# A change to a kernel

A Trainium2 kernel in Tile for eight cores. Each change is traced through the code before it is run; then its result is given, and at the end why.

## The inputs

From the reference program:

~~~python
kernel_name = 'mk_sandwich_d2_jaxref_r8_ad774d'
~~~

The reference program's inputs, by name, type and shape, before any split over the cores:

~~~text
L0_attn_hidden_states: bfloat16 [8, 256, 256]
L0_attn_w_qkv: bfloat16 [256, 768]
L0_attn_b_qkv: bfloat16 [768]
L0_attn_w_proj: bfloat16 [256, 256]
L0_attn_b_proj: bfloat16 [256]
L0_ffn_router_w: bfloat16 [256, 64]
L0_ffn_router_bias: bfloat16 [64]
L0_ffn_wg: bfloat16 [64, 256, 64]
L0_ffn_wu: bfloat16 [64, 256, 64]
L0_ffn_wd: bfloat16 [64, 64, 256]
L0_ffn_swg: bfloat16 [2, 256, 256]
L0_ffn_swu: bfloat16 [2, 256, 256]
L0_ffn_swd: bfloat16 [2, 256, 256]
L1_attn_W_in: bfloat16 [9248, 256]
L1_attn_conv_w: bfloat16 [512, 1, 4]
L1_attn_conv_b: bfloat16 [512]
L1_attn_A_log: bfloat16 [32]
L1_attn_D_param: bfloat16 [512]
L1_attn_dt_bias: bfloat16 [32]
L1_attn_W_out: bfloat16 [256, 512]
L1_ffn_W0: bfloat16 [1024, 256]
L1_ffn_bias0: bfloat16 [1024]
L1_ffn_W1: bfloat16 [256, 1024]
L1_ffn_bias1: bfloat16 [256]
~~~

## The kernel

This version passes the check below. Lines that stand in the diff are not repeated here, as marked.

~~~python
import math
import numpy as np
import ml_dtypes
from concourse import mybir
import concourse.bass as bass
BF = mybir.dt.bfloat16
F32 = mybir.dt.float32
ACTF = mybir.ActivationFunctionType
ALU = mybir.AluOpType
AX = mybir.AxisListType
def input_shard_spec():
    return {"L0_attn_hidden_states": (("core_a", "core_b", "hbm"), None, None)}
def _consts():
    bf = ml_dtypes.bfloat16
# ... lines 15 to 47 stand in the diff
        return bass.AP(tensor=ap1d.tensor, offset=ap1d.offset, ap=[[0, 128], [1, n]])
    from contextlib import ExitStack
    with ExitStack() as es:
        wp = es.enter_context(tc.tile_pool(name="wp", bufs=1))
# ... lines 52 to 90 stand in the diff
        nc.sync.dma_start(out=swu[:], in_=ins["L0_ffn_swu"].rearrange("s (p k) f -> p s k f", k=2))
        swd = wp.tile([128, 4, 256], BF, name="swd")
        nc.sync.dma_start(out=swd[:], in_=ins["L0_ffn_swd"].rearrange("s (m p) d -> p (s m) d", p=128))
# ... lines 94 to 110 stand in the diff
        cw = wp.tile([128, 512, 4], BF, name="cw", tag="ev", bufs=2)
# ... lines 112 to 121 stand in the diff
        wvT = wp.tile([128, 2, 512], BF, name="wvT")
        nc.sync.dma_start_transpose(out=wvT[:], in_=Win[0:512, :])
        wgtT = wp.tile([128, 2, 512], BF, name="wgtT")
        nc.sync.dma_start_transpose(out=wgtT[:], in_=Win[512:1024, :])
        wdtT = wp.tile([128, 2, 32], BF, name="wdtT")
        nc.sync.dma_start_transpose(out=wdtT[:], in_=Win[9216:9248, :])
        wBT, wCT = [], []
        for c in range(4):
            a = wp.tile([128, 2, 1024], BF, name=f"wBT{c}")
            nc.sync.dma_start_transpose(out=a[:], in_=Win[1024 + 1024 * c:2048 + 1024 * c, :])
            b = wp.tile([128, 2, 1024], BF, name=f"wCT{c}")
# ... lines 133 to 168 stand in the diff
            rs = sm.tile([128, 1], F32, name="rs", tag="rs", bufs=4)
            G.tensor_tensor(rs[:], ve[:], mhalf[:], op=ALU.pow)
            return rs
        def stats(src):
            st = sm.tile([128, 6], F32, name="st", tag="st", bufs=4)
            V.bn_stats(out=st[:], in_=src)
            mv = sm.tile([128, 2], F32, name="mv", tag="mv", bufs=4)
            V.bn_aggr(out=mv[:], in_=st[:])
            return mv, rstd(mv)
        def norm(src, dst):
            mv, rs = stats(src)
            V.tensor_scalar(dst, src, mv[:, 0:1], rs[:], op0=ALU.subtract, op1=ALU.mult)
        def post(y, xold, name):
            mv, rs = stats(y)
            tmp = sp.tile([128, 256], F32, name="lnt", tag="lnt")
            V.tensor_scalar(tmp[:], y, mv[:, 0:1], rs[:], op0=ALU.subtract, op1=ALU.mult)
# ... lines 185 to 192 stand in the diff
            o = ps[:, 0:128 * n].rearrange("p (k n) -> p k n", k=n)
            if eng is A:
                A.copy(dst, o)
            else:
# ... lines 197 to 211 stand in the diff
                        PE.matmul(o, w[:, k, 4 * m:4 * m + 4, :], xT[:, k, :], start=(k == 0), stop=False)
# ... lines 213 to 219 stand in the diff
            A.copy(va[:, t, :, 0:16], ps[:, 0:256].rearrange("p (h d) -> p h d", h=16))
            yield
            mx = []
            for kt in range(t + 1):
                K = slice(128 * kt, 128 * kt + 128)
                nm = sm.tile([128, 4, 4], F32, name="nm", tag="nm")
                bks = [wk() for _ in range(4)]
                if kt == t:
                    for i in range(4):
                        PE.matmul(v4(bks[i]), ident, mask.rearrange("p (o n) -> p o n", o=1).broadcast_to([128, 4, 128]), start=True, stop=True)
                for m in range(4):
                    for i in range(4):
                        R = slice(32 * i, 32 * i + 32)
                        PE.matmul(bks[i][:, 128 * m:128 * m + 128], qT[R, m, T], kT[R, m, K], start=(kt != t), stop=True, skip_group_check=True)
                for i in range(4):
# ... lines 235 to 248 stand in the diff
            V.tensor_tensor(q2[:], qT[:, :, T], ps[:, 0:512].rearrange("p (a b) -> p a b", a=4), op=ALU.add)
            yield
            av = acc()
            PE.matmul(av[:, 0:272], ident, zer[:], start=True, stop=True, skip_group_check=True)
            for kt in range(t + 1):
                K = slice(128 * kt, 128 * kt + 128)
                bks = [wk() for _ in range(4)]
                if kt == t:
                    for i in range(4):
                        PE.matmul(v4(bks[i]), mask, ident.rearrange("p (o n) -> p o n", o=1).broadcast_to([128, 4, 128]), start=True, stop=True)
                for m in range(4):
                    for i in range(4):
                        R = slice(32 * i, 32 * i + 32)
                        PE.matmul(bks[i][:, 128 * m:128 * m + 128], kT[R, m, K], q2[R, m, :], start=(kt != t), stop=True, skip_group_check=True)
                for i in range(4):
                    p = rot.tile([128, 4, 128], BF, name="P", tag="P", bufs=7)
                    A.activation(p[:], v4(bks[i]), ACTF.Exp)
                    for m in range(4):
                        h = 4 * m + i
                        PE.matmul(av[:, 17 * h:17 * h + 17], p[:, m, :], va[:, kt, h, :], start=False, stop=True, skip_group_check=True)
                yield
            av3 = av[:, 0:272].rearrange("p (h d) -> p h d", h=16)
            ri = sm.tile([128, 16], F32, name="ri", tag="ri")
            V.reciprocal(ri[:], av3[:, :, 16])
# ... lines 273 to 281 stand in the diff
            X1[t] = post(y[:, 0:256], xb[t][:], "x1")
            yield
        def moe(t):
            x1 = X1[t]
            xn = sp.tile([128, 256], BF, name="xn2", tag="xn", bufs=3)
# ... lines 287 to 295 stand in the diff
            V.tensor_tensor(sel[:], lg[:, 0:64], rbias[:], op=ALU.add)
            m8 = sm.tile([128, 8], F32, name="m8", tag="m8")
            V.max(m8[:], sel[:])
            nmx = sm.tile([128, 1], F32, name="nmx", tag="nmx")
            V.tensor_reduce(nmx[:], lg[:, 0:64], axis=AX.X, op=ALU.max, negate=True)
            ee = sm.tile([128, 64], F32, name="ee", tag="ee")
            A.activation(ee[:], lg[:, 0:64], ACTF.Exp, bias=nmx[:])
            em = sm.tile([128, 64], F32, name="em", tag="em")
            ssum = sm.tile([128, 1], F32, name="ssum", tag="ssum")
# ... lines 305 to 355 stand in the diff
        mst = {}
        def mamba(t):
            x2 = X2[t]
# ... lines 359 to 368 stand in the diff
            PE.matmul(vps[:], onesrow, bB[:, 0:512], start=False, stop=True)
# ... lines 370 to 385 stand in the diff
            A.activation(e1[:], ab[:], ACTF.Exp, scale=-1.0)
            l1 = sm.tile([128, 32], F32, name="l1", tag="l1")
            A.activation(l1[:], e1[:], ACTF.Ln, bias=1.0)
            dt = sm.tile([128, 32], F32, name="dt", tag="dt")
            V.scalar_tensor_tensor(dt[:], dps[:, 0:32], 0.0, l1[:], op0=ALU.max, op1=ALU.add)
# ... lines 391 to 397 stand in the diff
            V.tensor_copy(cum[:], cps[:, 0:32])
            c3 = sp.tile([128, 128], BF, name="c3", tag="c3")
            G.memset(c3[:, 96:128], 0.0)
            V.tensor_copy(c3[:, 0:32], cum[:])
            r1 = sm.tile([128, 32], F32, name="r1", tag="r1")
            V.tensor_tensor(r1[:], cum[:], c3[:, 0:32], op=ALU.subtract)
# ... lines 404 to 410 stand in the diff
                vs = wp.tile([128, 512], BF, name="vs")
                V.tensor_tensor(vs[:].rearrange("p (h d) -> p h d", h=32), val[:].rearrange("p (h d) -> p h d", h=32), es0[:].rearrange("p (h o) -> p h o", o=1).broadcast_to([128, 32, 16]), op=ALU.mult)
                mst["vs"] = vs
            else:
                ec = sm.tile([128, 32], F32, name="ec", tag="ec")
                A.activation(ec[:], cum[:], ACTF.Exp)
            dv = sp.tile([128, 512], BF, name="dv", tag="w1k", bufs=4)
            G.tensor_tensor(dv[:], val[:], Dbc[:], op=ALU.mult)
            yield
            Y = acc()
            PE.matmul(Y[:], ident, dv[:], start=True, stop=True, skip_group_check=True)
# ... lines 422 to 468 stand in the diff
                V.tensor_tensor(yg[:], Y[:], gate[:], op=ALU.mult)
            else:
                y1 = sp.tile([128, 512], F32, name="y1", tag="y1", bufs=1)
                V.tensor_tensor(y1[:].rearrange("p (h d) -> p h d", h=32), Yo[:].rearrange("p (h d) -> p h d", h=32), ec[:].rearrange("p (h o) -> p h o", o=1).broadcast_to([128, 32, 16]), op=ALU.mult)
                y2 = sp.tile([128, 512], F32, name="y2", tag="y2", bufs=1)
# ... lines 474 to 482 stand in the diff
            yield
        every = [wp.tile([128, 8, 256], BF, name=f"every{t}", tag="ev", bufs=2) for t in range(2)]
        mine = wp.tile([128, 2, 256], BF, name="mine")
        def ffn(t):
            x3 = X3[t]
# ... lines 488 to 498 stand in the diff
                    for k in range(2):
                        PE.matmul(o, w0T[k][:, 128 * n:128 * n + 128], xT[:, k, :], start=(k == 0), stop=False)
                    PE.matmul(o, bB[:, 544 + 128 * n:544 + 128 * n + 128], onesrow, start=False, stop=True)
                hh = rot.tile([128, 4, 128], BF, name="hT", tag="P", bufs=7)
# ... lines 503 to 509 stand in the diff
            mv, rs = stats(y[:, 0:256])
            tmp = sp.tile([128, 256], F32, name="lnt", tag="lnt")
            V.tensor_scalar(tmp[:], y[:, 0:256], mv[:, 0:1], rs[:], op0=ALU.subtract, op1=ALU.mult)
            V.tensor_tensor(mine[:, t, :], tmp[:], x3[:], op=ALU.add)
            yield
        X1, X2, X3 = {}, {}, {}
        def run(g, n=1000):
# ... lines 517 to 556 stand in the diff
                cc.remote_dma_broadcast_einops(every[t][:], mine[:, t], remote_sem=s, repeat="R p f -> S p R f")
            for t, s in ((0, s0), (1, s1)):
                cc.wait_inc(s, 16, acquire=[every[t][:]])
        for t in range(2):
            nc.sync.dma_start(out=out[:, 128 * t:128 * t + 128, :].rearrange("r p f -> p r f"), in_=every[t][:])
~~~

## The check

Each version is built for the chip and then run in the instruction-level simulator with its race detector on. The run must end, and the outputs must be finite and agree with the reference within bounds. A version can fail by a data race, a semaphore race, a deadlock, NaN or inf, wrong values, a read of memory that it has not written, or a refusal by the build. The simulator fills memory that was never written with NaN and refuses most reads of bytes that still belong to an earlier tile. Tile gives a tile its slot at its first write; tiles of one tag take their slots in the order in which the code first writes them, while other ready work may be reordered; a deadlock over slots is found when the kernel is built. The race detector takes semaphore waits and drains, with what follows from them, as order. Queue order serves between TensorE's matmuls and transposes, except in the row-tile case below; on another engine it does not order a compute instruction's write after an earlier compute instruction's read, whatever the distance. It also counts as data races, when nothing orders them, two engines on one PSUM bank and 32-partition quadrant, reads included; two matmuls from different row tiles of one tiling mode into one bank and quadrant; and two Pool instructions in which different Q7 cores both read or both write the same 16 partitions, the cores being counted from each operand's start partition. A wait on an engine's compute instruction covers its earlier compute instructions. Most reads of SBUF or PSUM bytes last written under another tensor's name are refused, padding included.

## Change 1, to the kernel above

~~~diff
--- before.py
+++ after.py
@@ -15,33 +15,33 @@
     ident = np.eye(128, dtype=np.float32)
     q = np.arange(128)
     mask = np.where(q[None, :] <= q[:, None], 0.0, -1.0e30).astype(np.float32)
-    posrow = np.zeros((128, 256), np.float32)
-    posrow[0] = 1.0
-    posrow[1] = np.arange(256)
+    rows = np.zeros((2, 1280), np.float32)
+    rows[0, 0:256] = 1.0
+    rows[1, 0:256] = np.arange(256)
     slopes = np.float32([2.0 ** (-0.5 * (i + 1)) for i in range(16)])
-    browq = np.zeros((128, 512), np.float32)
-    browk = np.zeros((128, 512), np.float32)
     for h in range(16):
         r = slopes[h]
         for s in range(3):
             v = np.float32(np.asarray(r, bf))
-            browq[0, 32 * h + 17 + s] = v
+            rows[0, 256 + 32 * h + 17 + s] = v
             r = np.float32(r - v)
-            browk[1, 32 * h + 17 + s] = 1.0
-        browk[0, 32 * h + 16] = 1.0
+            rows[1, 768 + 32 * h + 17 + s] = 1.0
+        rows[0, 256 + 32 * h + 16] = 1.0
     eh = np.zeros((128, 32), np.float32)
     for s in range(3):
         for h in range(32):
             eh[32 * s + h, h] = 1.0
-    big = np.concatenate([ident, mask, posrow, browq, browk, eh], axis=1).astype(bf)
+    big = np.concatenate([ident, mask, eh], axis=1).astype(bf)
+    rows = rows.astype(bf)
     tri = (q[:, None] <= q[None, :]).astype(np.float32)
     tri2 = (q[:, None] > q[None, :]).astype(np.float32)
-    return big, np.concatenate([tri, tri2], axis=1).astype(np.float32)
+    return big, rows, np.concatenate([tri, tri2], axis=1).astype(np.float32)
 def kernel(tc, ins, outs):
     nc = tc.nc
     out = outs[0]
     PE, V, A, G = nc.tensor, nc.vector, nc.scalar, nc.gpsimd
-    cb_np, tri_np = _consts()
+    cb_np, row_np, tri_np = _consts()
+    row_d = nc.inline_tensor(row_np, name="kconst_row")
     cb_d = nc.inline_tensor(cb_np, name="kconst_bf")
     tri_d = nc.inline_tensor(tri_np, name="kconst_f32")
     def bcast(ap1d, n):
@@ -52,39 +52,57 @@
         sp = es.enter_context(tc.tile_pool(name="sp", bufs=2))
         sm = es.enter_context(tc.tile_pool(name="sm", bufs=2))
         rot = es.enter_context(tc.tile_pool(name="rot", bufs=4))
-        stg = es.enter_context(tc.tile_pool(name="stg", bufs=2))
         pw = es.enter_context(tc.tile_pool(name="pw", bufs=4, space=bass.MemoryType.PSUM))
-        pp = es.enter_context(tc.tile_pool(name="pp", bufs=2, space=bass.MemoryType.PSUM))
+        pp = es.enter_context(tc.tile_pool(name="pp", bufs=1, space=bass.MemoryType.PSUM))
         pa = es.enter_context(tc.tile_pool(name="pa", bufs=2, space=bass.MemoryType.PSUM))
         def wk(dt=F32):
             return pw.tile([128, 512 if dt == F32 else 1024], dt, name="wk", tag="wk")
-        def pk(dt=F32):
-            return pp.tile([128, 512 if dt == F32 else 1024], dt, name="pk", tag="pk")
+        def pk(t, dt=F32):
+            return pp.tile([128, 512 if dt == F32 else 1024], dt, name=f"pk{t}", tag=f"pk{t}")
         def acc():
             return pa.tile([128, 512], F32, name="acc", tag="acc")
         x_in = ins["L0_attn_hidden_states"]
-        xb = []
+        cst = wp.tile([128, 288], BF, name="cst")
+        rowc = wp.tile([128, 1280], BF, name="rowc")
+        bA = wp.tile([128, 1024], BF, name="bA")
+        wqkv = wp.tile([128, 2, 768], BF, name="wqkv")
+        va = wp.tile([128, 2, 16, 17], BF, name="va")
+        mhalf = wp.tile([128, 1], F32, name="mhalf")
+        bB = wp.tile([128, 1824], BF, name="bB")
+        zer = wp.tile([128, 272], BF, name="zer")
+        wqp = wp.tile([128, 2, 16, 32], BF, name="wqp", tag="at_wqp")
+        wkp = wp.tile([128, 2, 16, 32], BF, name="wkp", tag="at_wkp")
+        npads = [wp.tile([128, 512], BF, name=f"npad{t}") for t in range(2)]
+        xb = [wp.tile([128, 256], BF, name=f"xb{t}") for t in range(2)]
+        nc.sync.dma_start(out=xb[0][:], in_=x_in[0, 0:128, :])
+        nc.sync.dma_start(out=wqkv[:], in_=ins["L0_attn_w_qkv"].rearrange("(k p) n -> p k n", k=2))
+        G.memset(mhalf[:], -0.5)
+        G.memset(rowc[:], 0.0)
+        V.memset(wkp[:], 0.0)
+        G.memset(wqp[:], 0.0)
+        G.memset(bA[:], 0.0)
+        A.dma_start(out=cst[:], in_=cb_d[:, :])
+        nc.sync.dma_start(out=rowc[0:2, :], in_=row_d[:, :])
+        nc.sync.dma_start(out=bA[0:1, 0:768], in_=ins["L0_attn_b_qkv"].rearrange("(o n) -> o n", o=1))
+        A.dma_start(out=xb[1][:], in_=x_in[0, 128:256, :])
+        nc.sync.dma_start(out=bA[0:1, 768:1024], in_=ins["L0_attn_b_proj"].rearrange("(o n) -> o n", o=1))
+        A.preload_act_table_set("natural_log_exp_and_others")
+        G.memset(va[:], 1.0)
+        G.memset(zer[:], 0.0)
         for t in range(2):
-            xt = wp.tile([128, 256], BF, name=f"xb{t}")
-            nc.sync.dma_start(out=xt[:], in_=x_in[0, 128 * t:128 * t + 128, :])
-            xb.append(xt)
-        cst = wp.tile([128, cb_np.shape[1]], BF, name="cst")
-        nc.sync.dma_start(out=cst[:], in_=cb_d[:, :])
-        ident, mask, posrow = cst[:, 0:128], cst[:, 128:256], cst[:, 256:512]
-        browq, browk, eh = cst[:, 512:1024], cst[:, 1024:1536], cst[:, 1536:1568]
-        onesrow = cst[:, 256:384]
-        wqkv = wp.tile([128, 2, 768], BF, name="wqkv")
-        nc.sync.dma_start(out=wqkv[:], in_=ins["L0_attn_w_qkv"].rearrange("(k p) n -> p k n", k=2))
-        bA = wp.tile([128, 1024], BF, name="bA")
-        G.memset(bA[:], 0.0)
-        nc.sync.dma_start(out=bA[0:1, 0:768], in_=ins["L0_attn_b_qkv"].rearrange("(o n) -> o n", o=1))
-        nc.sync.dma_start(out=bA[0:1, 768:1024], in_=ins["L0_attn_b_proj"].rearrange("(o n) -> o n", o=1))
+            G.memset(npads[t][:], 0.0)
+        G.memset(bB[:], 0.0)
+        ident, mask, eh = cst[:, 0:128], cst[:, 128:256], cst[:, 256:288]
+        posrow, browq, browk = rowc[:, 0:256], rowc[:, 256:768], rowc[:, 768:1280]
+        onesrow = rowc[:, 0:128]
         wproj = wp.tile([128, 2, 256], BF, name="wproj")
         nc.sync.dma_start(out=wproj[:], in_=ins["L0_attn_w_proj"].rearrange("(k p) n -> p k n", k=2))
         rw = wp.tile([128, 2, 64], BF, name="rw")
         nc.sync.dma_start(out=rw[:], in_=ins["L0_ffn_router_w"].rearrange("(p k) n -> p k n", k=2))
         rbias = wp.tile([128, 64], BF, name="rbias")
         nc.sync.dma_start(out=rbias[:], in_=bcast(ins["L0_ffn_router_bias"][:], 64))
+        alog = wp.tile([128, 32], BF, name="alog")
+        nc.sync.dma_start(out=alog[:], in_=bcast(ins["L1_attn_A_log"][:], 32))
         swg = wp.tile([128, 2, 2, 256], BF, name="swg")
         nc.sync.dma_start(out=swg[:], in_=ins["L0_ffn_swg"].rearrange("s (p k) f -> p s k f", k=2))
         swu = wp.tile([128, 2, 2, 256], BF, name="swu")
@@ -94,17 +112,14 @@
         NCH = 8
         wg, wu, wd = [], [], []
         for c in range(NCH):
-            a = stg.tile([128, 8, 2, 64], BF, name="wga", tag="wga")
+            a = wp.tile([128, 8, 2, 64], BF, name=f"wg{c}")
             nc.sync.dma_start(out=a[:], in_=ins["L0_ffn_wg"][8 * c:8 * c + 8].rearrange("e (p k) f -> p e k f", k=2))
-            b = stg.tile([128, 8, 2, 64], BF, name="wua", tag="wua")
+            b = wp.tile([128, 8, 2, 64], BF, name=f"wu{c}")
             nc.sync.dma_start(out=b[:], in_=ins["L0_ffn_wu"][8 * c:8 * c + 8].rearrange("e (p k) f -> p e k f", k=2))
-            d = wp.tile([128, 4, 256], BF, name=f"wd{c}", tag=f"wd{c}")
+            d = wp.tile([128, 4, 256], BF, name=f"wd{c}")
             nc.sync.dma_start(out=d[:], in_=ins["L0_ffn_wd"][8 * c:8 * c + 8].rearrange("(m e) f d -> (e f) m d", e=2))
-            for (lst, src, nm) in ((wg, a, "wgr"), (wu, b, "wur")):
-                r = wp.tile([128, 4, 2, 128], BF, name=f"{nm}{c}", tag=f"{nm}{c}")
-                for k in range(2):
-                    G.tensor_copy(r[:, :, k, :].rearrange("p m (e f) -> p m e f", e=2).bitcast(mybir.dt.uint32), src[:].rearrange("p (m e) k f -> p m e k f", e=2)[:, :, :, k, :].bitcast(mybir.dt.uint32))
-                lst.append(r)
+            wg.append(a)
+            wu.append(b)
             wd.append(d)
         tri = wp.tile([128, 256], F32, name="tri")
         nc.sync.dma_start(out=tri[:], in_=tri_d[:, :])
@@ -112,10 +127,6 @@
         nc.sync.dma_start(out=cw[:].rearrange("p a b -> p (a b)"), in_=bcast(ins["L1_attn_conv_w"][:, :, :].flatten(), 2048))
         Dbc = wp.tile([128, 512], BF, name="Dbc")
         nc.sync.dma_start(out=Dbc[:], in_=bcast(ins["L1_attn_D_param"][:], 512))
-        alog = wp.tile([128, 32], BF, name="alog")
-        nc.sync.dma_start(out=alog[:], in_=bcast(ins["L1_attn_A_log"][:], 32))
-        bB = wp.tile([128, 1824], BF, name="bB")
-        G.memset(bB[:], 0.0)
         for nm, o, n in (("L1_attn_conv_b", 0, 512), ("L1_attn_dt_bias", 512, 32), ("L1_ffn_bias0", 544, 1024), ("L1_ffn_bias1", 1568, 256)):
             nc.sync.dma_start(out=bB[0:1, o:o + n], in_=ins[nm].rearrange("(o n) -> o n", o=1))
         Win = ins["L1_attn_W_in"]
@@ -133,36 +144,24 @@
             nc.sync.dma_start_transpose(out=b[:], in_=Win[5120 + 1024 * c:6144 + 1024 * c, :])
             wBT.append(a)
             wCT.append(b)
-        woT = wp.tile([128, 4, 256], BF, name="woT", tag="wd0")
+        woT = wp.tile([128, 4, 256], BF, name="woT")
         nc.sync.dma_start_transpose(out=woT[:], in_=ins["L1_attn_W_out"][:, :])
         w0T = []
         w1T = []
         for k in range(2):
-            a = wp.tile([128, 1, 1024], BF, name=f"w0T{k}", tag=f"w{'gu'[k]}r0")
+            a = wp.tile([128, 1, 1024], BF, name=f"w0T{k}")
             nc.sync.dma_start_transpose(out=a[:], in_=ins["L1_ffn_W0"][:, 128 * k:128 * k + 128])
             w0T.append(a[:, 0, :])
-            a = wp.tile([128, 4, 256], BF, name=f"w1T{k}", tag=f"w{'gu'[k]}r1")
+            a = wp.tile([128, 4, 256], BF, name=f"w1T{k}")
             nc.sync.dma_start_transpose(out=a[:], in_=ins["L1_ffn_W1"][:, 512 * k:512 * k + 512])
             w1T.append(a)
-        mhalf = wp.tile([128, 1], F32, name="mhalf")
-        G.memset(mhalf[:], -0.5)
-        wqp = wp.tile([128, 2, 16, 32], BF, name="wqp", tag="at_wqp")
-        wkp = wp.tile([128, 2, 16, 32], BF, name="wkp", tag="at_wkp")
-        G.memset(wqp[:], 0.0)
-        V.memset(wkp[:], 0.0)
         for k in range(2):
-            V.tensor_scalar(wqp[:, k, :, 0:16], wqkv[:, k, 0:256].rearrange("p (h d) -> p h d", h=16), 1.0 / 16.0, None, op0=ALU.mult)
             V.tensor_copy(wkp[:, k, :, 0:16], wqkv[:, k, 256:512].rearrange("p (h d) -> p h d", h=16))
-        V.tensor_scalar(browq[0:1].rearrange("p (h c) -> p h c", h=16)[:, :, 0:16], bA[0:1, 0:256].rearrange("p (h d) -> p h d", h=16), 1.0 / 16.0, None, op0=ALU.mult)
+            A.mul(wqp[:, k, :, 0:16], wqkv[:, k, 0:256].rearrange("p (h d) -> p h d", h=16), 1.0 / 16.0)
         V.tensor_copy(browk[0:1].rearrange("p (h c) -> p h c", h=16)[:, :, 0:16], bA[0:1, 256:512].rearrange("p (h d) -> p h d", h=16))
-        zer = wp.tile([128, 272], BF, name="zer")
-        G.memset(zer[:], 0.0)
-        selc = wp.tile([128, 64, 64], BF, name="selc")
-        G.tensor_copy(selc[:], ident[:, 0:64].rearrange("p (e o) -> p e o", o=1).broadcast_to([128, 64, 64]))
+        A.mul(browq[0:1].rearrange("p (h c) -> p h c", h=16)[:, :, 0:16], bA[0:1, 0:256].rearrange("p (h d) -> p h d", h=16), 1.0 / 16.0)
         qT = wp.tile([128, 4, 256], BF, name="qT", tag="at_qT")
         kT = wp.tile([128, 4, 256], BF, name="kT", tag="at_kT")
-        va = wp.tile([128, 2, 16, 17], BF, name="va")
-        G.memset(va[:], 1.0)
         def rstd(mv):
             ve = sm.tile([128, 1], F32, name="ve", tag="ve", bufs=4)
             V.tensor_scalar(ve[:], mv[:, 1:2], 1e-5, None, op0=ALU.add)
@@ -185,8 +184,8 @@
             xn = sp.tile([128, 256], F32, name=name, tag=name)
             V.tensor_tensor(xn[:], tmp[:], xold, op=ALU.add)
             return xn
-        def transT(src_aps, dst, eng):
-            ps = pk(BF)
+        def transT(t, src_aps, dst, eng):
+            ps = pk(t, BF)
             n = len(src_aps)
             for i, s in enumerate(src_aps):
                 PE.transpose(ps[:, 128 * i:128 * i + 128], s, ident)
@@ -197,15 +196,17 @@
                 V.tensor_copy(dst, o)
         def v4(ps):
             return ps[:].rearrange("p (a b) -> p a b", a=4)
-        Pt = {}
+        wj = wp.tile([128, 4, 2, 512], BF, name="wj")
+        aexp = wp.tile([128, 32], F32, name="aexp")
+        A.activation(aexp[:], alog[:], ACTF.Exp)
         def attn(t):
             T = slice(128 * t, 128 * t + 128)
             xn = sp.tile([128, 256], BF, name="xn1", tag="xn", bufs=3)
             norm(xb[t][:], xn[:])
             xT = sp.tile([128, 2, 128], BF, name="x1T", tag="xT", bufs=4)
-            transT([xn[:, 0:128], xn[:, 128:256]], xT[:], V)
+            transT(t, [xn[:, 0:128], xn[:, 128:256]], xT[:], V)
             for (w, br, dst) in ((wkp, browk, kT), (wqp, browq, qT)):
-                ps = pk()
+                ps = wk()
                 for m in range(4):
                     o = ps[:, 128 * m:128 * m + 128]
                     for k in range(2):
@@ -213,7 +214,7 @@
                     PE.matmul(o, br[:, 128 * m:128 * m + 128], posrow[:, T], start=False, stop=True)
                 A.copy(dst[:, :, T], v4(ps))
                 yield
-            ps = pk()
+            ps = pk(t)
             for k in range(2):
                 PE.matmul(ps[:, 0:256], xT[:, k, :], wqkv[:, k, 512:768], start=(k == 0), stop=False)
             PE.matmul(ps[:, 0:256], onesrow, bA[:, 512:768], start=False, stop=True)
@@ -235,14 +236,13 @@
                     V.tensor_reduce(nm[:, :, i], v4(bks[i]), axis=AX.X, op=ALU.max, negate=True)
                 mx.append(nm)
                 yield
-            npad = sp.tile([128, 512], BF, name="npad", tag="w1k", bufs=4)
-            G.memset(npad[:], 0.0)
+            npad = npads[t]
             dst = npad[:].rearrange("p (a b) -> p a b", a=16)[:, :, 16]
             if t == 0:
                 V.tensor_copy(dst, mx[0][:].rearrange("p a b -> p (a b)"))
             else:
                 V.tensor_tensor(dst, mx[0][:].rearrange("p a b -> p (a b)"), mx[1][:].rearrange("p a b -> p (a b)"), op=ALU.min)
-            ps = pk(BF)
+            ps = pk(t, BF)
             for m in range(4):
                 PE.transpose(ps[:, 128 * m:128 * m + 128], npad[:, 128 * m:128 * m + 128], ident)
             q2 = sp.tile([128, 4, 128], BF, name="q2", tag="w1k", bufs=4)
@@ -273,9 +273,9 @@
             at = sp.tile([128, 256], BF, name="at", tag="at")
             V.tensor_tensor(at[:].rearrange("p (h d) -> p h d", h=16), av3[:, :, 0:16], ri[:].rearrange("p (h o) -> p h o", o=1).broadcast_to([128, 16, 16]), op=ALU.mult)
             aT = sp.tile([128, 2, 128], BF, name="aT", tag="xT", bufs=4)
-            transT([at[:, 0:128], at[:, 128:256]], aT[:], V)
-            yield
-            y = pk()
+            transT(t, [at[:, 0:128], at[:, 128:256]], aT[:], V)
+            yield
+            y = pk(t)
             for k in range(2):
                 PE.matmul(y[:, 0:256], aT[:, k, :], wproj[:, k, :], start=(k == 0), stop=False)
             PE.matmul(y[:, 0:256], onesrow, bA[:, 768:1024], start=False, stop=True)
@@ -287,9 +287,9 @@
             norm(x1[:], xn[:])
             xn_k = xn[:].rearrange("p (n k) -> p k n", k=2)
             xT = sp.tile([128, 2, 128], BF, name="x2T", tag="xT", bufs=4)
-            transT([xn_k[:, 0, :], xn_k[:, 1, :]], xT[:], V)
-            yield
-            lg = pk()
+            transT(t, [xn_k[:, 0, :], xn_k[:, 1, :]], xT[:], V)
+            yield
+            lg = pk(t)
             for k in range(2):
                 PE.matmul(lg[:, 0:64], xT[:, k, :], rw[:, k, :], start=(k == 0), stop=(k == 1))
             sel = sm.tile([128, 64], F32, name="sel", tag="sel")
@@ -305,51 +305,44 @@
             V.scalar_tensor_tensor(em[:], sel[:], m8[:, 3:4], ee[:], op0=ALU.is_ge, op1=ALU.mult, accum_out=ssum[:])
             rsum = sm.tile([128, 1], F32, name="rsum", tag="rsum")
             V.reciprocal(rsum[:], ssum[:])
-            cmb = sp.tile([128, 128], BF, name="cmb", tag="cmb")
-            G.memset(cmb[:], 0.0)
-            V.tensor_scalar(cmb[:, 0:64], em[:], rsum[:], None, op0=ALU.mult)
-            cT = sp.tile([128, 1, 128], BF, name="cT", tag="cT")
-            transT([cmb[:]], cT[:], V)
+            cmb = sm.tile([128, 64], F32, name="cmb", tag="cmb")
+            V.tensor_scalar(cmb[:], em[:], rsum[:], None, op0=ALU.mult)
             yield
             y = acc()
-            first = True
-            for ci, c in enumerate([NCH] + list(range(NCH))):
-                g, u = wk(), wk()
-                for (ps, w, sw) in ((g, wg, swg), (u, wu, swu)):
-                    for j in range(4):
+            order = [NCH] + list(range(NCH))
+            hs = {}
+            for ci in range(NCH + 2):
+                if ci <= NCH:
+                    c = order[ci]
+                    g, u = wk(), wk()
+                    for (ps, w, sw) in ((g, wg, swg), (u, wu, swu)):
                         for k in range(2):
-                            if c < NCH:
-                                lhs = w[c][:, j, k, :]
-                            else:
-                                lhs = sw[:, j // 2, k, 128 * (j % 2):128 * (j % 2) + 128]
-                            PE.matmul(ps[:, 128 * j:128 * j + 128], lhs, xT[:, k, :], start=(k == 0), stop=(k == 1))
-                sg = rot.tile([128, 512], BF, name="sg", tag="ra")
-                A.activation(sg[:], g[:], ACTF.Silu)
-                h = rot.tile([128, 512], BF, name="h", tag="P", bufs=7)
-                if c < NCH:
-                    cbk = wk()
-                    for j in range(4):
-                        m = 4 * c + j
-                        lhs = selc[:, 2 * m:2 * m + 2, :]
-                        PE.matmul(cbk[:, 128 * j:128 * j + 128], lhs, cT[:, 0, :], start=True, stop=True)
+                            rhs = w[c][:, :, k, :] if c < NCH else sw[:, :, k, :]
+                            PE.matmul(ps[:], xT[:, k, :], rhs, start=(k == 0), stop=(k == 1))
+                    sg = rot.tile([128, 512], BF, name="sg", tag="ra")
+                    A.activation(sg[:], g[:], ACTF.Silu)
                     gu = rot.tile([128, 512], BF, name="gu", tag="rb")
                     V.tensor_tensor(gu[:], sg[:], u[:], op=ALU.mult)
-                    V.tensor_tensor(h[:], gu[:], cbk[:], op=ALU.mult)
-                else:
-                    V.tensor_tensor(h[:], sg[:], u[:], op=ALU.mult)
-                for j in range(4):
-                    rhs = wd[c][:, j, :] if c < NCH else swd[:, j, :]
-                    PE.matmul(y[:, 0:256], h[:, 128 * j:128 * j + 128], rhs, start=first, stop=(ci == NCH and j == 3))
-                    first = False
+                    if c < NCH:
+                        h = rot.tile([128, 512], BF, name="h", tag="rc")
+                        G.tensor_tensor(h[:].rearrange("p (e f) -> p e f", e=8), gu[:].rearrange("p (e f) -> p e f", e=8), cmb[:, 8 * c:8 * c + 8].rearrange("p (e o) -> p e o", o=1).broadcast_to([128, 8, 64]), op=ALU.mult)
+                    else:
+                        h = gu
+                    hs[ci] = h
+                if ci > 0:
+                    c = order[ci - 1]
+                    h = hs.pop(ci - 1)
+                    hT = rot.tile([128, 4, 128], BF, name="hT", tag="P", bufs=7)
+                    transT(t, [h[:, 128 * j:128 * j + 128] for j in range(4)], hT[:], A if ci % 2 else V)
+                    for j in range(4):
+                        rhs = wd[c][:, j, :] if c < NCH else swd[:, j, :]
+                        PE.matmul(y[:, 0:256], hT[:, j, :], rhs, start=(ci == 1 and j == 0), stop=(ci == NCH + 1 and j == 3))
+                if t == 0 and 2 <= ci:
+                    j, k = (ci - 2) // 2, (ci - 2) % 2
+                    G.tensor_tensor(wj[:, j, k, :], wvT[:, k, :], cw[:, :, j], op=ALU.mult)
                 yield
             X2[t] = post(y[:, 0:256], x1[:], "x2")
             yield
-        wj = wp.tile([128, 4, 2, 512], BF, name="wj")
-        for j in range(4):
-            for k in range(2):
-                G.tensor_tensor(wj[:, j, k, :], wvT[:, k, :], cw[:, :, j], op=ALU.mult)
-        aexp = wp.tile([128, 32], F32, name="aexp")
-        A.activation(aexp[:], alog[:], ACTF.Exp)
         x3T = wp.tile([128, 2, 259], BF, name="x3T")
         G.memset(x3T[:, :, 0:3], 0.0)
         BT0 = [wp.tile([128, 8, 128], BF, name=f"BT0_{i}", tag=f"at_{n}") for i, n in enumerate(("wqp", "wkp", "qT", "kT"))]
@@ -359,10 +352,10 @@
             xn = sp.tile([128, 256], BF, name="xn3", tag="xn", bufs=3)
             norm(x2[:], xn[:])
             o0 = 3 + 128 * t
-            transT([xn[:, 0:128], xn[:, 128:256]], x3T[:, :, o0:o0 + 128], V)
+            transT(t, [xn[:, 0:128], xn[:, 128:256]], x3T[:, :, o0:o0 + 128], V)
             xt = [x3T[:, k, o0:o0 + 128] for k in range(2)]
             yield
-            vps = pk()
+            vps = wk()
             for j in range(4):
                 for k in range(2):
                     PE.matmul(vps[:], x3T[:, k, 128 * t + j:128 * t + j + 128], wj[:, j, k, :], start=(j == 0 and k == 0), stop=False)
@@ -370,16 +363,17 @@
             val = sp.tile([128, 512], BF, name="val", tag="val")
             A.activation(val[:], vps[:], ACTF.Silu)
             yield
-            gps = pk()
+            gps = wk()
             for k in range(2):
                 PE.matmul(gps[:], xt[k], wgtT[:, k, :], start=(k == 0), stop=(k == 1))
             gate = sp.tile([128, 512], BF, name="gate", tag="gate")
             A.activation(gate[:], gps[:], ACTF.Silu)
             yield
-            dps = pk()
+            dps = pk(t)
             for k in range(2):
                 PE.matmul(dps[:, 0:32], xt[k], wdtT[:, k, :], start=(k == 0), stop=False)
             PE.matmul(dps[:, 0:32], onesrow, bB[:, 512:544], start=False, stop=True)
+            A.preload_act_table_set("natural_log_exp_and_others")
             ab = sm.tile([128, 32], F32, name="ab", tag="ab")
             A.activation(ab[:], dps[:, 0:32], ACTF.Abs)
             e1 = sm.tile([128, 32], F32, name="e1", tag="e1")
@@ -391,7 +385,7 @@
             ld = sm.tile([128, 32], F32, name="ld", tag="ld")
             V.scalar_tensor_tensor(ld[:], dt[:], -1.0, aexp[:], op0=ALU.mult, op1=ALU.mult)
             yield
-            cps = pk()
+            cps = pk(t)
             PE.matmul(cps[:, 0:32], tri[:, 0:128], ld[:], start=True, stop=True)
             PE.matmul(cps[:, 32:64], tri[:, 128:256], ld[:], start=True, stop=True)
             cum = sm.tile([128, 32], F32, name="cum", tag="cum")
@@ -404,7 +398,7 @@
             V.tensor_copy(c3[:, 32:64], r1[:])
             V.tensor_tensor(c3[:, 64:96], r1[:], c3[:, 32:64], op=ALU.subtract)
             cT = sp.tile([128, 1, 128], BF, name="cumT", tag="cumT")
-            transT([c3[:]], cT[:], V)
+            transT(t, [c3[:]], cT[:], V)
             if t == 0:
                 es0 = sm.tile([128, 32], F32, name="es0", tag="es0")
                 A.activation(es0[:], cps[:, 32:64], ACTF.Exp)
@@ -422,47 +416,58 @@
             if t == 1:
                 Yo = acc()
                 PE.matmul(Yo[:], ident, zer[:, 0:1].broadcast_to([128, 512]), start=True, stop=True, skip_group_check=True)
-            for g in range(8):
-                c, o = g // 2, 512 * (g % 2)
-                bp, cp = wk(), wk()
-                for (ps, w) in ((bp, wBT), (cp, wCT)):
-                    for j in range(4):
-                        for k in range(2):
-                            PE.matmul(ps[:, 128 * j:128 * j + 128], w[c][:, k, o + 128 * j:o + 128 * j + 128], xt[k], start=(k == 0), stop=(k == 1))
-                if t == 0:
-                    BT = BT0[g // 2][:, 4 * (g % 2):4 * (g % 2) + 4, :]
-                else:
-                    BT = rot.tile([128, 4, 128], BF, name="BT", tag="BT", bufs=2)[:]
-                A.copy(BT, v4(bp))
-                CT = rot.tile([128, 4, 128], BF, name="CT", tag="ra")
-                A.copy(CT[:], v4(cp))
-                db = wk()
-                for j in range(4):
-                    h = 4 * g + j
-                    PE.matmul(db[:, 128 * j:128 * j + 128], eh[:, h:h + 1].broadcast_to([128, 128]), cT[:, 0, :], start=True, stop=True)
-                df = rot.tile([128, 4, 128], F32, name="df", tag="df", bufs=2)
-                cm = rot.tile([128, 4, 128], F32, name="cm", tag="cm", bufs=1)
-                G.affine_select(cm[:], cum[:, 4 * g:4 * g + 4].rearrange("p (h o) -> p h o", o=1).broadcast_to([128, 4, 128]), [[0, 4], [1, 128]], ALU.is_ge, 1.0e30, base=0, channel_multiplier=-1)
-                V.tensor_tensor(df[:], v4(db), cm[:], op=ALU.subtract)
-                L = rot.tile([128, 4, 128], BF, name="L", tag="rb")
-                A.activation(L[:], df[:], ACTF.Exp)
-                cbp = wk()
-                for j in range(4):
-                    PE.matmul(cbp[:, 128 * j:128 * j + 128], BT[:, j, :], CT[:, j, :], start=True, stop=True)
-                M = rot.tile([128, 4, 128], BF, name="M", tag="P", bufs=7)
-                V.tensor_tensor(M[:], v4(cbp), L[:], op=ALU.mult)
-                for j in range(4):
-                    h = 4 * g + j
-                    PE.matmul(Y[:, 16 * h:16 * h + 16], M[:, j, :], val[:, 16 * h:16 * h + 16], start=False, stop=True, skip_group_check=True)
-                if t == 1:
-                    cop = wk()
-                    for j in range(4):
-                        PE.matmul(cop[:, 128 * j:128 * j + 128], BT0[g // 2][:, 4 * (g % 2) + j, :], CT[:, j, :], start=True, stop=True)
-                    Mo = rot.tile([128, 4, 128], BF, name="Mo", tag="P", bufs=7)
-                    A.copy(Mo[:], v4(cop))
+            st = {}
+            for gi in range(9):
+                if gi < 8:
+                    g = gi
+                    c, o = g // 2, 512 * (g % 2)
+                    bp, cp = wk(), wk()
+                    for (ps, w) in ((bp, wBT), (cp, wCT)):
+                        for j in range(4):
+                            for k in range(2):
+                                PE.matmul(ps[:, 128 * j:128 * j + 128], w[c][:, k, o + 128 * j:o + 128 * j + 128], xt[k], start=(k == 0), stop=(k == 1))
+                    if t == 0:
+                        BT = BT0[g // 2][:, 4 * (g % 2):4 * (g % 2) + 4, :]
+                    else:
+                        BT = rot.tile([128, 4, 128], BF, name="BT", tag="BT", bufs=3)[:]
+                    A.copy(BT, v4(bp))
+                    CT = rot.tile([128, 4, 128], BF, name="CT", tag="ra")
+                    A.copy(CT[:], v4(cp))
+                    db = pk(t)
                     for j in range(4):
                         h = 4 * g + j
-                        PE.matmul(Yo[:, 16 * h:16 * h + 16], Mo[:, j, :], mst["vs"][:, 16 * h:16 * h + 16], start=False, stop=True, skip_group_check=True)
+                        PE.matmul(db[:, 128 * j:128 * j + 128], eh[:, h:h + 1].broadcast_to([128, 128]), cT[:, 0, :], start=True, stop=True)
+                    df = rot.tile([128, 4, 128], F32, name="df", tag="df", bufs=2)
+                    cm = rot.tile([128, 4, 128], F32, name="cm", tag="cm", bufs=2)
+                    G.affine_select(cm[:], cum[:, 4 * g:4 * g + 4].rearrange("p (h o) -> p h o", o=1).broadcast_to([128, 4, 128]), [[0, 4], [1, 128]], ALU.is_ge, 1.0e30, base=0, channel_multiplier=-1)
+                    V.tensor_tensor(df[:], v4(db), cm[:], op=ALU.subtract)
+                    L = rot.tile([128, 4, 128], BF, name="L", tag="rb")
+                    A.activation(L[:], df[:], ACTF.Exp)
+                    st[g] = (BT, CT, L)
+                if gi > 0:
+                    g = gi - 1
+                    BT, CT, L = st.pop(g)
+                    cbp = wk()
+                    for j in range(4):
+                        PE.matmul(cbp[:, 128 * j:128 * j + 128], BT[:, j, :], CT[:, j, :], start=True, stop=True)
+                    M = rot.tile([128, 4, 128], BF, name="M", tag="P", bufs=7)
+                    V.tensor_tensor(M[:], v4(cbp), L[:], op=ALU.mult)
+                    if t == 1:
+                        cop = wk()
+                        for j in range(4):
+                            PE.matmul(cop[:, 128 * j:128 * j + 128], BT0[g // 2][:, 4 * (g % 2) + j, :], CT[:, j, :], start=True, stop=True)
+                        Mo = rot.tile([128, 4, 128], BF, name="Mo", tag="rc")
+                        if g % 4 == 3:
+                            A.copy(Mo[:], v4(cop))
+                        else:
+                            V.tensor_copy(Mo[:], v4(cop))
+                    for j in range(4):
+                        h = 4 * g + j
+                        PE.matmul(Y[:, 16 * h:16 * h + 16], M[:, j, :], val[:, 16 * h:16 * h + 16], start=False, stop=True, skip_group_check=True)
+                    if t == 1:
+                        for j in range(4):
+                            h = 4 * g + j
+                            PE.matmul(Yo[:, 16 * h:16 * h + 16], Mo[:, j, :], mst["vs"][:, 16 * h:16 * h + 16], start=False, stop=True, skip_group_check=True)
                 yield
             yg = sp.tile([128, 512], BF, name="yg", tag="w1k", bufs=4)
             if t == 0:
@@ -474,9 +479,9 @@
                 V.tensor_tensor(y2[:], Y[:], y1[:], op=ALU.add)
                 V.tensor_tensor(yg[:], y2[:], gate[:], op=ALU.mult)
             yT = sp.tile([128, 4, 128], BF, name="yT", tag="w1k", bufs=4)
-            transT([yg[:, 128 * i:128 * i + 128] for i in range(4)], yT[:], V)
-            yield
-            yo = pk()
+            transT(t, [yg[:, 128 * i:128 * i + 128] for i in range(4)], yT[:], V)
+            yield
+            yo = pk(t)
             for i in range(4):
                 PE.matmul(yo[:, 0:256], yT[:, i, :], woT[:, i, :], start=(i == 0), stop=(i == 3))
             X3[t] = post(yo[:, 0:256], x2[:], "x3")
@@ -488,11 +493,11 @@
             xn = sp.tile([128, 256], BF, name="xn4", tag="xn", bufs=3)
             norm(x3[:], xn[:])
             xT = sp.tile([128, 2, 128], BF, name="x4T", tag="xT", bufs=4)
-            transT([xn[:, 0:128], xn[:, 128:256]], xT[:], V)
+            transT(t, [xn[:, 0:128], xn[:, 128:256]], xT[:], V)
             hT = []
             for g in range(2):
                 yield
-                ps = pk()
+                ps = pk(t)
                 for j in range(4):
                     n = 4 * g + j
                     o = ps[:, 128 * j:128 * j + 128]
@@ -503,7 +508,7 @@
                 A.activation(hh[:], v4(ps), ACTF.Gelu)
                 hT.append(hh)
             yield
-            y = pk()
+            y = pk(t)
             for n in range(8):
                 PE.matmul(y[:, 0:256], hT[n // 4][:, n % 4, :], w1T[n // 4][:, n % 4, :], start=(n == 0), stop=False)
             PE.matmul(y[:, 0:256], onesrow, bB[:, 1568:1824], start=False, stop=True)
@@ -517,40 +522,14 @@
             for _ in range(n):
                 if next(g, "end") == "end":
                     return
-        aA, aB = attn(0), attn(1)
-        run(aA, 1)
-        for _ in range(14):
-            run(aB, 1)
-            run(aA, 1)
-        run(aA)
-        mA = moe(0)
-        run(mA, 2)
-        run(aB)
-        mB = moe(1)
-        run(mB, 2)
-        run(mA, 3)
-        for _ in range(5):
-            run(mB, 1)
-            run(mA, 1)
-        run(mA)
-        sA = mamba(0)
-        for _ in range(5):
-            run(sA, 1)
-            run(mB, 1)
-        run(mB)
-        sB = mamba(1)
-        run(sA, 1)
-        for _ in range(5):
-            run(sA, 1)
-            run(sB, 1)
-        run(sA)
-        fA = ffn(0)
-        for _ in range(4):
-            run(sB, 2)
-            run(fA, 1)
-        run(fA)
-        run(sB)
-        run(ffn(1))
+        gens = {"a": [attn(0), attn(1)], "m": [moe(0), moe(1)], "s": [mamba(0), mamba(1)], "f": [ffn(0), ffn(1)]}
+        def go(spec):
+            for w in spec.split():
+                run(gens[w[0]]["AB".index(w[1])], int(w[2:] or 1))
+        go("aA1 aA2 aB1 aA2 aB2 aA1 aB1 aA1 aB1 aB1 aA1 aB1 aA1 mA2 aB1 mA1 aB1 mA1 aB1 mA1 aB1 mB1 mA1 mB1 mA1")
+        go("mA1 mB1 mA1 mB1 mA1 mB1 mA1 mB1 mA9 mB1 sA1 mB1 sA2 mB1 mB1 sA1 mB1 mB9")
+        go("sA1 sA2 sB1 sA1 sB2 sA2 sB1 sA2 sB1 sA9")
+        go("sB3 fA1 sB3 fA1 sB9 fA9 fB9")
         with tc.collective(replica_groups=[list(range(8))], shared_outs=[every[0][:], every[1][:]], sems=2) as cc:
             s0, s1 = cc.sems
             for t, s in ((0, s0), (1, s1)):
~~~

### Trace

1. The diff in order.
 - `_consts`: `posrow`, `browq`, `browk` become `rows` [2,1280]; `big` shrinks to 288 columns.
 - Pools: `stg` is dropped; `pp` goes to bufs=1 with tags `pk0`, `pk1`.
 - Preamble: `rowc`, `npads`, `xb` and others are allocated early, with memsets and DMAs reordered.
 - Weights: `wg`/`wu` are loaded directly; `woT`, `w0T`, `w1T` get their own space; `selc` goes.
 - Attention: q/k projections use `wk()`; `npad` is persistent; the rest uses `pk(t)`.
 - MoE: token-major g/u, Pool scaling by `cmb`, transposes one trip late; `wj` is built inside.
 - Mamba: the group loop is skewed by one trip; `db` uses `pk(t)`; tag `rc` is new.
 - Schedule: `go` strings replace the run calls.

2. The constants. Old rows: `browq[0, 32h+17+s] = v`, `browk[1, 32h+17+s] = 1.0`, `browk[0, 32h+16] = 1.0`. New slices: `posrow, browq, browk = rowc[:, 0:256], rowc[:, 256:768], rowc[:, 768:1280]`. So browq starts at 256 and browk at 768.
 - `rows[0, 256 + 32 * h + 17 + s] = v` lands at browq[0, 32h+17+s]: same.
 - `rows[1, 768 + 32 * h + 17 + s] = 1.0` lands at browk[1, 32h+17+s]: same.
 - `rows[0, 256 + 32 * h + 16] = 1.0` lands at browq[0, 32h+16]. The old line set browk. For h=0 the index is 272 where browk would need 784; for h=15 it is 752 against 1264.
 Does any later write fill browk column 16? `V.tensor_copy(browk[0:1]...[:, :, 0:16], ...)` covers 0..15 only, and `wkp` is zero beyond column 15. So browk[0, 32h+16] stays 0, and the matching browq entry is 1.

3. What column 16 carries. kT row 16 of each head is wkp (0) plus browk[0]*1 plus browk[1]*pos, which is now 0; before it was 1. In qT row 16 is now 1, formerly 0. First score pass: q16*k16 is 1*0 now and 0*1 before, both 0, so `nm` (the negated row maximum) is unchanged.
 Second pass: `npad` puts `nm` at column 16 of each head, and q2 = qT + npad transposed, so q2 row 16 is 1 + nm. `PE.matmul(bks[i]..., kT[R, m, K], q2[R, m, :], ...)` multiplies this by kT row 16, which is 0. The maximum is no longer subtracted. `A.activation(p[:], v4(bks[i]), ACTF.Exp)` takes no bias, so nothing else subtracts it.

4. Is that harmless, since softmax does not change under a shift? Only if exp stays finite. The remaining terms are q·k/16 on rows 0..15 and, on rows 17..19, slope times key position. `slopes[0]` is 2^-0.5 = 0.7071. For t=0 the last key is 127, giving 89.8; fp32 exp overflows near 88.7. For t=1, kt=1, key 255 gives 180.3, and key 200 gives 141.4. The mask, -1e30 above the diagonal, leaves the late queries' own late keys. Normalised content of ordinary size cannot bring 180 below 88.7. With h=1, slope 0.5, position 255 gives 127.5, also beyond the limit. Thus `p` holds +inf.
 Column 16 of `va` is 1, so the sum is inf, `V.reciprocal` gives 0, and `at` is ±inf (or NaN) times 0, which is NaN. It goes through `wproj` into X1 and to the output.

5. Does a build refusal come earlier? PSUM: `pw` 4 banks, `pk0` 1, `pk1` 1, `pa` 2, total 8. SBUF: `stg` frees 8 KiB and `selc` 8 KiB; the separate woT, w0T, w1T take 10, `npads` 2, `rc` 4, `cm` 2, `BT` 1, so growth is about 3 KiB, small. The g/u matmul streams `w[c][:, :, k, :]`, 8x64 = 512 elements, into one 512-column bank, within the bank limit. Pool operands (`gu`, `cmb`, `h`, `wj`) are all in SBUF. The Trainium skill bars Pool from PSUM (PSUM — Partial Sum Buffer); no new Pool line reads it.

6. Does one `pk0` slot deadlock? In mamba(0), `cps` is followed by transT of `c3` on the same tag, while `es0` reads `cps[:, 32:64]` later in the text. The transposes must await that read. `es0` runs on ScalarE and needs the cps matmuls; the transT copy is on VectorE. No edge leads from the transposes back to `es0`, and ready work may be reordered: no cycle.
 Elsewhere each pk tile is read before the next of its t is written: `lg` feeds `sel`, `nmx`, `ee`; `db` is consumed by `df`.

7. The `acc` slots. attn(0) has 8 yields, attn(1) 10, moe 13, mamba 16. av0 is opened on aA trip 6 and finished by 7; av1 on aB trip 7. moe(0) opens y at mA trip 3, when av1 is live and av0 done: two tiles. moe(1) opens y at mB trip 3, after aB ended. Mamba(0) opens Y on sA trip 6, after mA ended and mB ended. Mamba(1) opens Y and Yo at `sB3`, after `sA9`. At most two live.

8. MoE indices. Block j of `h` holds experts 2j, 2j+1 of the chunk, as `wd`'s `(e f) m d` does; the shared pair's column 128j matches `swd` (s m). `wj` is written at ci 2..9, (j,k) = (0,0)..(3,1), all eight, in moe(0), before mamba(0). Held tiles: `h` of the previous trip in `rc`, or `gu` in `rb`, 4 slots each, two streams: enough. In mamba, `BT` has 3 slots and one is carried over.

9. First writers. `rowc` is memset by Pool, then rows 0..1 by DMA, both under its own name; `npads`, `bA`, `bB`, `va`, `zer` are memset before their partial writes. Tile orders these overlaps. `onesrow` row 1 is arange as before, against bias rows that are zero there.

10. Weighing: allocation, slots and indices show no earlier fault. The misplaced 1.0 removes the maximum subtraction on every schedule, and the position bias alone takes exp past fp32. The forecast is inf in `P` and NaN in the attention result.

Verdict before the run: it produces NaN or inf (chance of passing: 3 in 100).

### Result

The version produced NaN or inf.

~~~text
concourse.bass_interp.WorkerFailure: Worker process crashed during simulation: 1 (exit code 1), 2 (exit code 1), 3 (exit code 1), 4 (exit code 1), 5 (exit code 1), 6 (exit code 1), 7 (exit code 1), 8 (exit code 1)
Worker 1 raised bass_rust.NonfiniteError: dt.float32@wk_406_set:[[512, 128], [1, 512]]_acted has 4 nonfinite elements, 0.006103515625%
(The other workers' errors are in this exception's `raised`, and on stderr.)
~~~

## Trying a fix

Steps 2 to 4 found this fault. `NonfiniteError` on `wk_406_set` (`[[512, 128], [1, 512]]`, 4 elements, 0.0061%) is likely their `ACTF.Exp` passing 88.7 at head 0's last keys. The 1.0 at `256 + 32 * h + 16` belongs at 768, in `browk`.

~~~diff
--- before.py
+++ after.py
@@ -27,5 +27,5 @@
             r = np.float32(r - v)
             rows[1, 768 + 32 * h + 17 + s] = 1.0
-        rows[0, 256 + 32 * h + 16] = 1.0
+        rows[0, 768 + 32 * h + 16] = 1.0
     eh = np.zeros((128, 32), np.float32)
     for s in range(3):
~~~

With kT row 16 back at 1 and qT row 16 at 0, the second pass adds the negated maximum from `npad`, so every exponent is near or below 0. Only an inline constant changes; slots, banks and order stay as built. The remaining risk is a race or wrong value later in the MoE or Mamba rewrite that the early stop hid; the trace's checks of those make this small. Chance of passing: 90 in 100.

The patched version passed the check.

The run confirms that the moved 1.0 was the fault and that it hid no second failure in the simulator; the patched version was not run on a chip. The patch cures the fault: it adds no order, gives up no overlap and keeps the whole rewrite. The pass covers the other hunks together, not each one tested alone.

## Why change 1 failed

The rule comes from the arithmetic of the code: exp exceeds fp32 above about 88.7, so a softmax whose raw scores can pass that needs a per-row shift, such as the row maximum, taken off first. Here the subtraction is a product, the `nm` column of `npad` against a 1 in the key row. Before the change `browk[0, 32 * h + 16] = 1.0` supplied that 1.

On a chip the same sums reach the exp. For scores near 180 at t=1 its result exceeds what fp32 or bf16 holds, and an infinite sum gives reciprocal 0 and inf times 0. So the attention result would be ruined there too (not run).

The trace in hindsight. The forecast was right, with the right cause. Step 2 decided it by placing index 272 in browq where 784 was due; steps 3 and 4 carried it to the overflow.

Two details are loose. Step 7 dates the MoE `y` by its `acc()` call in trip 3. Its first write, where Tile gives the slot, is the matmul at `ci == 1`, in trip 4; for moe(0) that comes after av1's last read in aB trip 9, so av1 and that `y` need not hold slots together. The bound of two stands. Step 9 lists `zer` among the tiles with later partial writes, but it is only read after its memset. Recounted, these hold: 752 against 1264, 89.8, 180.3, 141.4 and 127.5; growth of about 3 KiB; 8 PSUM banks; yields of 8, 10, 13 and 16.

The failing run stopped at four nonfinite elements under a `wk` name that ends in `_acted`. This fits the result of the exp that reads such a bank, whose scores are themselves finite by step 4; the later NaN of step 4 is not shown by it. The patched version's pass settles, for the simulator, the doubts on space, `pk0` slots, `acc` slots and first writers in steps 5 to 9.

To carry over. When several constant rows are packed into one table, map every old write to its new column offset one by one. A constant that looks interchangeable in a product, here 1 times 0, may pair with a term added to only one operand later.
